# Attention phase: one shared seven-bank PSUM ring for the max-pass scores, the exp-pass scores and the small transposes and denominators, with reciprocal slices placed after either kind of score

A Trainium2 kernel in raw Bass, reviewed for correctness before it was run.

## The reference

~~~python
import numpy as np
import jax
import jax.numpy as jnp
def _softmax(x, axis=-1):
    return jax.nn.softmax(x, axis=axis)
def _gelu(x):
    return jax.nn.gelu(x, approximate=True)
def _silu(x):
    return jax.nn.silu(x)
def _sigmoid(x):
    return jax.nn.sigmoid(x)
def _layernorm(x, axis=-1, eps=1e-05):
    m = jnp.mean(x, axis=axis, keepdims=True)
    v = jnp.var(x, axis=axis, keepdims=True)
    return (x - m) / jnp.sqrt(v + eps)
def _scatter_add(tgt, idx, src, axis=0):
    return tgt.at[idx].add(src)
def _segment_sum(src, seg, n):
    return jax.ops.segment_sum(src, seg, n)
kernel_name = 'mk_seq_preln_d1_jaxref_r4_bfd567'
def setup_inputs(seed: int=0):
    np.random.seed(seed)
    _w = jnp.asarray
    def _L0_attn_setup():
        import jax, jax.numpy as jnp
        import numpy as np
        EMBED = 512
        D_COMPR = 128
        D_ROPE = 128
        N_HEADS = 8
        HEAD_DIM = D_COMPR // N_HEADS
        B, S = (4, 512)
        def _lin(x, w, b):
            return jnp.einsum('bsi,oi->bso', x, w) + b
        def _rope_emb(seq_len):
            inv_freq = 1.0 / 10000.0 ** (jnp.arange(0, D_ROPE, 2, dtype=jnp.float32) / D_ROPE)
            t = jnp.arange(seq_len, dtype=jnp.float32)
            freqs = jnp.einsum('i,j->ij', t, inv_freq)
            return jnp.concatenate([freqs, freqs], axis=-1)
        def _apply_rope(x, emb):
            cos, sin = (jnp.cos(emb), jnp.sin(emb))
            x1, x2 = jnp.split(x, 2, axis=-1)
            rot = jnp.concatenate([-x2, x1], axis=-1)
            return x * cos + rot * sin
        key = jax.random.key(seed)
        ks = jax.random.split(key, 20)
        sc = 0.02
        inp = {'x': jax.random.normal(ks[0], (B, S, EMBED), dtype=jnp.float32)}
        def w(k, o, i):
            return jax.random.normal(k, (o, i), dtype=jnp.float32) * sc
        inp['CQ_w'] = w(ks[1], D_COMPR, EMBED)
        inp['CQ_b'] = jnp.zeros((D_COMPR,), jnp.float32)
        inp['CQC_w'] = w(ks[2], D_COMPR - D_ROPE, D_COMPR)
        inp['CQC_b'] = jnp.zeros((D_COMPR - D_ROPE,), jnp.float32)
        inp['CQR_w'] = w(ks[3], D_ROPE, EMBED)
        inp['CQR_b'] = jnp.zeros((D_ROPE,), jnp.float32)
        inp['CKV_w'] = w(ks[4], D_COMPR, EMBED)
        inp['CKV_b'] = jnp.zeros((D_COMPR,), jnp.float32)
        inp['CKR_w'] = w(ks[5], D_ROPE, EMBED)
        inp['CKR_b'] = jnp.zeros((D_ROPE,), jnp.float32)
        inp['CKC_w'] = w(ks[6], D_COMPR - D_ROPE, D_COMPR)
        inp['CKC_b'] = jnp.zeros((D_COMPR - D_ROPE,), jnp.float32)
        inp['CV_w'] = w(ks[7], D_COMPR, D_COMPR)
        inp['CV_b'] = jnp.zeros((D_COMPR,), jnp.float32)
        inp['OUT_w'] = w(ks[8], EMBED, D_COMPR)
        inp['OUT_b'] = jnp.zeros((EMBED,), jnp.float32)
        return inp
    _L0_attn_in = _L0_attn_setup()
    def _L0_ffn_setup():
        import jax, jax.numpy as jnp
        import numpy as np
        B, S, D = (2, 512, 512)
        E, H, TOP_K = (8, 352, 2)
        SH = 352
        ROUTED_SCALE = 2.5
        key = jax.random.key(seed)
        ks = jax.random.split(key, 8)
        std = 0.02
        return {'x': jax.random.normal(ks[0], (B, S, D), jnp.float32), 'gate_w': jax.random.normal(ks[1], (E, D), jnp.float32) * std, 'w1': jax.random.normal(ks[2], (E, D, H), jnp.float32) * std, 'w3': jax.random.normal(ks[3], (E, D, H), jnp.float32) * std, 'w2': jax.random.normal(ks[4], (E, H, D), jnp.float32) * std, 'sw1': jax.random.normal(ks[5], (D, SH), jnp.float32) * std, 'sw3': jax.random.normal(ks[6], (D, SH), jnp.float32) * std, 'sw2': jax.random.normal(ks[7], (SH, D), jnp.float32) * std}
    _L0_ffn_in = _L0_ffn_setup()
    _d = {'L0_attn_x': _L0_attn_in['x'], 'L0_attn_CQ_w': _L0_attn_in['CQ_w'], 'L0_attn_CQ_b': _L0_attn_in['CQ_b'], 'L0_attn_CQC_w': _L0_attn_in['CQC_w'], 'L0_attn_CQC_b': _L0_attn_in['CQC_b'], 'L0_attn_CQR_w': _L0_attn_in['CQR_w'], 'L0_attn_CQR_b': _L0_attn_in['CQR_b'], 'L0_attn_CKV_w': _L0_attn_in['CKV_w'], 'L0_attn_CKV_b': _L0_attn_in['CKV_b'], 'L0_attn_CKR_w': _L0_attn_in['CKR_w'], 'L0_attn_CKR_b': _L0_attn_in['CKR_b'], 'L0_attn_CKC_w': _L0_attn_in['CKC_w'], 'L0_attn_CKC_b': _L0_attn_in['CKC_b'], 'L0_attn_CV_w': _L0_attn_in['CV_w'], 'L0_attn_CV_b': _L0_attn_in['CV_b'], 'L0_attn_OUT_w': _L0_attn_in['OUT_w'], 'L0_attn_OUT_b': _L0_attn_in['OUT_b'], 'L0_ffn_gate_w': _L0_ffn_in['gate_w'], 'L0_ffn_w1': _L0_ffn_in['w1'], 'L0_ffn_w2': _L0_ffn_in['w2'], 'L0_ffn_w3': _L0_ffn_in['w3'], 'L0_ffn_sw1': _L0_ffn_in['sw1'], 'L0_ffn_sw2': _L0_ffn_in['sw2'], 'L0_ffn_sw3': _L0_ffn_in['sw3']}
    _x0 = _d['L0_attn_x']
    _d['L0_attn_x'] = jax.random.normal(jax.random.fold_in(jax.random.key(seed), 1), (2, 2048, 512), dtype=_x0.dtype)
    del _x0
    return _d
def reference(L0_attn_x, L0_attn_CQ_w, L0_attn_CQ_b, L0_attn_CQC_w, L0_attn_CQC_b, L0_attn_CQR_w, L0_attn_CQR_b, L0_attn_CKV_w, L0_attn_CKV_b, L0_attn_CKR_w, L0_attn_CKR_b, L0_attn_CKC_w, L0_attn_CKC_b, L0_attn_CV_w, L0_attn_CV_b, L0_attn_OUT_w, L0_attn_OUT_b, L0_ffn_gate_w, L0_ffn_w1, L0_ffn_w2, L0_ffn_w3, L0_ffn_sw1, L0_ffn_sw2, L0_ffn_sw3):
    def _L0_attn_ref(x, CQ_w, CQ_b, CQC_w, CQC_b, CQR_w, CQR_b, CKV_w, CKV_b, CKR_w, CKR_b, CKC_w, CKC_b, CV_w, CV_b, OUT_w, OUT_b):
        import jax, jax.numpy as jnp
        import numpy as np
        EMBED = 512
        D_COMPR = 128
        D_ROPE = 128
        N_HEADS = 8
        HEAD_DIM = D_COMPR // N_HEADS
        B, S = (4, 512)
        def _lin(x, w, b):
            return jnp.einsum('bsi,oi->bso', x, w) + b
        def _rope_emb(seq_len):
            inv_freq = 1.0 / 10000.0 ** (jnp.arange(0, D_ROPE, 2, dtype=jnp.float32) / D_ROPE)
            t = jnp.arange(seq_len, dtype=jnp.float32)
            freqs = jnp.einsum('i,j->ij', t, inv_freq)
            return jnp.concatenate([freqs, freqs], axis=-1)
        def _apply_rope(x, emb):
            cos, sin = (jnp.cos(emb), jnp.sin(emb))
            x1, x2 = jnp.split(x, 2, axis=-1)
            rot = jnp.concatenate([-x2, x1], axis=-1)
            return x * cos + rot * sin
        b, s, _ = x.shape
        gelu = lambda t: jax.nn.gelu(t, approximate=False)
        cq = gelu(_lin(x, CQ_w, CQ_b))
        cqc = _lin(cq, CQC_w, CQC_b)
        cqr = _lin(x, CQR_w, CQR_b)
        ckv = gelu(_lin(x, CKV_w, CKV_b))
        ckr = _lin(x, CKR_w, CKR_b)
        ckc = _lin(ckv, CKC_w, CKC_b)
        emb = _rope_emb(s)
        cqr = _apply_rope(cqr, emb)
        ckr = _apply_rope(ckr, emb)
        Q = gelu(jnp.concatenate([cqc, cqr], axis=-1))
        K = gelu(jnp.concatenate([ckc, ckr], axis=-1))
        V = _lin(ckv, CV_w, CV_b)
        Q = Q.reshape(b, s, N_HEADS, HEAD_DIM).transpose(0, 2, 1, 3)
        K = K.reshape(b, s, N_HEADS, HEAD_DIM).transpose(0, 2, 1, 3)
        V = V.reshape(b, s, N_HEADS, HEAD_DIM).transpose(0, 2, 1, 3)
        scale = 1.0 / np.sqrt(HEAD_DIM).astype(np.float32)
        scores = jnp.einsum('bhqd,bhkd->bhqk', Q, K) * scale
        causal = jnp.triu(jnp.ones((s, s), dtype=bool), k=1)
        scores = jnp.where(causal[None, None], -jnp.inf, scores)
        attn = jax.nn.softmax(scores, axis=-1)
        out = jnp.einsum('bhqk,bhkd->bhqd', attn, V)
        out = out.transpose(0, 2, 1, 3).reshape(b, s, D_COMPR)
        return _lin(out, OUT_w, OUT_b)
    def _L0_ffn_ref(x, gate_w, w1, w2, w3, sw1, sw2, sw3):
        import jax, jax.numpy as jnp
        import numpy as np
        B, S, D = (2, 512, 512)
        E, H, TOP_K = (8, 352, 2)
        SH = 352
        ROUTED_SCALE = 2.5
        b, s, d = x.shape
        xt = x.reshape(b * s, d)
        scores = jax.nn.sigmoid(xt @ gate_w.T)
        top_scores, top_idx = jax.lax.top_k(scores, TOP_K)
        top_scores = top_scores / (jnp.sum(top_scores, axis=-1, keepdims=True) + 1e-20)
        top_scores = top_scores * ROUTED_SCALE
        combine = jnp.sum(jax.nn.one_hot(top_idx, E, dtype=xt.dtype) * top_scores[..., None], axis=1)
        h = jnp.einsum('td,edh->eth', xt, w1)
        u = jnp.einsum('td,edh->eth', xt, w3)
        y = jnp.einsum('eth,ehd->etd', jax.nn.silu(h) * u, w2)
        routed = jnp.einsum('etd,te->td', y, combine)
        shared = jax.nn.silu(xt @ sw1) * (xt @ sw3) @ sw2
        return (routed + shared).reshape(b, s, d)
    x = L0_attn_x
    x = x + _L0_attn_ref(_layernorm(x, axis=-1), L0_attn_CQ_w, L0_attn_CQ_b, L0_attn_CQC_w, L0_attn_CQC_b, L0_attn_CQR_w, L0_attn_CQR_b, L0_attn_CKV_w, L0_attn_CKV_b, L0_attn_CKR_w, L0_attn_CKR_b, L0_attn_CKC_w, L0_attn_CKC_b, L0_attn_CV_w, L0_attn_CV_b, L0_attn_OUT_w, L0_attn_OUT_b)
    x = x + _L0_ffn_ref(_layernorm(x, axis=-1), L0_ffn_gate_w, L0_ffn_w1, L0_ffn_w2, L0_ffn_w3, L0_ffn_sw1, L0_ffn_sw2, L0_ffn_sw3)
    return x
_drawn_inputs = setup_inputs
def setup_inputs(seed=0):
    import zlib
    import numpy as np
    out = dict(_drawn_inputs(seed))
    spreads = {'L0_attn_CQ_b': (0.0, 0.1),
     'L0_attn_CQR_b': (0.0, 0.8),
     'L0_attn_CKV_b': (0.0, 0.8),
     'L0_attn_CKR_b': (0.0, 0.8),
     'L0_attn_CV_b': (0.0, 0.332),
     'L0_attn_OUT_b': (0.0, 0.1)}
    factors = {'L0_attn_CQR_w': 8.0, 'L0_attn_CKV_w': 8.0, 'L0_attn_CKR_w': 8.0, 'L0_attn_CV_w': 7.888}
    for name, (base, spread) in spreads.items():
        noise = np.random.default_rng([zlib.crc32(name.encode()), seed]).standard_normal(out[name].shape)
        drawn = base * np.exp(spread * noise) if base else spread * noise
        out[name] = jnp.asarray(drawn.astype(out[name].dtype))
    for name, factor in factors.items():
        out[name] = (out[name] * factor).astype(out[name].dtype)
    return out
~~~

## The kernel before

This version passed the check below.

Parts that the change does not touch are left out, as marked.

~~~python
import numpy as np
import concourse.bass as bass
from concourse import mybir
from contextlib import ExitStack
B, S, D = 2, 2048, 512
T = B * S
C = 128
NH, HD = 8, 16
E, H = 8, 352
TOP_K, ROUTED_SCALE = 2, 2.5
P = 128
DC = D // P
NT = T // P
TB = S // P
CH = 512
NCH = T // CH
CT = CH // P
QC = S // CH
HC = -(-H // P)
HP = HC * P
HL = H - (HC - 1) * P
G = 4
NG = NH // G
VW = 32
NB = TOP_K * T // P + E - 1
NU = B * NG
NA, NBK = 3, 3
TERMS = [(0, 0), (0, 1), (1, 0), (1, 1), (0, 2), (2, 0)]
KR = len(TERMS) * HD
KM = KR + 3
N_RC = 4
EPS = 1e-5
NEG = -1e30
fp32, bf16, fp16, i32 = mybir.dt.float32, mybir.dt.bfloat16, mybir.dt.float16, mybir.dt.int32
ALU = mybir.AluOpType
ACT = mybir.ActivationFunctionType
AX = mybir.AxisListType
CONST = {}
_at = 0
for _n, _w in (("ident", P), ("iota_p", P), ("iota_b", NB), ("rev8", NT * E), ("iota_be", NB * E),
               ("token", TOP_K * NT), ("spare_row", 1), ("den", P)):
    CONST[_n] = (_at, _at + _w)
    _at += _w
CONST_W = _at
CB = {n: (i * P, (i + 1) * P) for i, n in enumerate(("ident", "mask", "mask_t", "before", "ones"))}
def constants():
    c = np.zeros((P, CONST_W), np.float32)
    put = lambda n, v: c.__setitem__((slice(None), slice(*CONST[n])), v)
    put("ident", np.eye(P))
    put("iota_p", np.arange(P)[None])
    put("iota_b", np.arange(NB)[None])
    put("rev8", np.tile(E - np.arange(E), NT)[None])
    put("iota_be", np.repeat(np.arange(NB), E)[None])
    put("token", np.tile(np.arange(NT) * P, TOP_K)[None] + np.arange(P)[:, None] - T)
    put("spare_row", T + np.arange(P)[:, None])
    den = np.zeros((P, P), np.float32)
    for j in range(G):
        den[j * VW + HD, j * VW:(j + 1) * VW] = 1
    put("den", den)
    cb = np.zeros((P, 5 * P), np.float32)
    cb[:, 0:P] = np.eye(P)
    cb[:, P:2 * P] = np.where(np.arange(P)[None] > np.arange(P)[:, None], NEG, 0)
    cb[:, 2 * P:3 * P] = np.where(np.arange(P)[:, None] > np.arange(P)[None], NEG, 0)
    cb[:, 3 * P:4 * P] = np.arange(P)[:, None] < np.arange(P)[None]
    cb[:, 4 * P:5 * P] = 1
    inv = 1.0 / 10000.0 ** (np.arange(0, C, 2, dtype=np.float32) / np.float32(C))
    f = np.arange(S, dtype=np.float32)[None] * inv.astype(np.float32)[:, None]
    f = np.concatenate([f, f]).astype(np.float64)
    sin = np.sin(f)
# ... lines 70 to 80 left out
def attention_plan():
    chunks = [(u, c if u % 2 == 0 else QC - 1 - c) for u in range(NU) for c in range(QC)]
    a_items, b_items, size = [], [], []
    for n, (un, c) in enumerate(chunks):
# ... lines 85 to 91 left out
        for kt in range(last + 1):
            w = CH - max(kt - c * CT, 0) * P
            for j in range(G):
                b_items.append((w, ("B", n, un, c, kt, j)))
                if j == 1 and kt:
                    b_items.append((0, ("PV", n, un, c, kt - 1)))
                if j == 1 and kt == 0 and n:
                    b_items.append((0, ("PV", n - 1, *chunks[n - 1], (chunks[n - 1][1] + 1) * CT - 1)))
            if kt == 0 and n:
                b_items.append((0, ("OC", n - 1, *chunks[n - 1])))
    n = len(chunks) - 1
    b_items += [(0, ("PV", n, *chunks[n], (chunks[n][1] + 1) * CT - 1)), (0, ("OC", n, *chunks[n]))]
    to_rows, to_b, to_out = 2600, 5 * 1024, 1500
    lag = max(size) + to_b + to_rows
    plan, due = [], []
    done = {"a": 0, "b": 0}
    def emit(w, item, side):
        plan.append(item)
        done[side] += w
        while due and due[0][0] <= done["a"] + done["b"]:
            plan.append(due.pop(0)[1])
    def later(distance, item):
        due.append((done["a"] + done["b"] + distance, item))
        due.sort(key=lambda x: x[0])
    at = 0
    for w, item in b_items:
        while at < len(a_items) and done["a"] < done["b"] + lag:
            emit(*a_items[at], "a")
            n = a_items[at][1][1]
            at += 1
            if at == len(a_items) or a_items[at][1][1] != n:
                plan.append(("NP", n, *chunks[n]))
                later(to_rows, ("TR", n, *chunks[n]))
        emit(w, item, "b")
        if item[0] == "OC":
            later(to_out, ("OT", *item[1:]))
    plan += [x[1] for x in due]
    spread, left = [], []
    for x, item in enumerate(plan):
        if item[0] in ("TR", "OT"):
            spread += left
            left = []
        spread.append(item)
        if item[0] == "OT":
            left = [("RC", item[1], q) for q in range(N_RC)]
        elif left and item[0] == "A":
            spread.append(left.pop(0))
        if not any(y[0] == "A" for y in plan[x:]):
            spread += left
            left = []
    return chunks, spread + left
def program(nc, io):
    ctx = ExitStack()
    with ctx:
        sb = lambda name, shape, dt=fp32: ctx.enter_context(nc.sbuf_tensor(name, shape, dt))
        sem = lambda name: ctx.enter_context(nc.semaphore(name))
        dram = lambda name, shape, dt=fp32: nc.dram_tensor(name, shape, dt, kind="Internal").ap()
        qk_parts = dram("qk_parts", [2, 3, C, T], bf16)
        v_rows = dram("v_rows", [T, NH * VW])
        attn_cols = dram("attn_cols", [C, T])
        xn2_rows = dram("xn2_rows", [T + P, D])
        const = sb("const", [P, CONST_W])
        constb = sb("constb", [P, 5 * P], bf16)
        cf = lambda n: const[:, CONST[n][0]:CONST[n][1]]
        cbf = lambda n: constb[:, CB[n][0]:CB[n][1]]
        ident, identb = cf("ident"), cbf("ident")
        out_wt = sb("out_wt", [P, D])
        out_b = sb("out_b", [P, D])
# ... lines 160 to 168 left out
        def carve(words, dt=fp32):
            a = arena[:, cursor[0]:cursor[0] + words]
            cursor[0] += words
            assert cursor[0] <= sh_at
            return a if dt is fp32 else a.bitcast(dt)
        rope = carve(2 * S).rearrange("p (a n) -> p a n", a=2)
        x_in = [carve(CT * D).rearrange("p (t n) -> p t n", t=CT) for _ in range(2)]
        xn_t = [carve(DC * CH).rearrange("p (c n) -> p c n", c=DC) for _ in range(2)]
        gel = [carve(CH) for _ in range(3)]
        rot = [carve(CH) for _ in range(2)]
        rest, rest_k = carve(CH), carve(CH)
        parts = [carve(2 * 3 * CH // 2, bf16).rearrange("p (a b n) -> p a b n", a=2, b=3) for _ in range(2)]
        v_out = [carve(CT * NH * VW).rearrange("p (t h w) -> p t h w", t=CT, h=NH) for _ in range(2)]
        w_in = carve(3 * D).rearrange("p (a n) -> p a n", a=3)
# ... lines 183 to 199 left out
        PS = 2 * G
        probs = carve(PS * CH).rearrange("p (s n) -> p s n", s=PS)
        o_sb = [carve(CH) for _ in range(2)]
        n_sb = [carve(CH) for _ in range(2)]
        inv_den = carve(CH)
        assert cursor[0] <= beside
        b_proj = sb("b_proj", [P, 3])
# ... lines 207 to 210 left out
        N_NORM = 14
# ... lines 212 to 218 left out
        XR = 8
# ... lines 220 to 227 left out
        sel_b = sb("sel_b", [P, NT * E], bf16)
        GR = 4
        x1f, oh_at = x1[:, :, :].rearrange("p a n -> p (a n)"), 6 * NT * E
        oh_row = x1f[:, oh_at:oh_at + 2 * GR * P].rearrange("p (k r n) -> p k r n", k=2, r=GR)
        oh_at += 2 * GR * P
        oh_blk = x1f[:, oh_at:oh_at + 2 * GR * 2 * NB].rearrange("p (k r a n) -> p k r a n", k=2, r=GR, a=2)
        token_rel = sb("token_rel", [P, TOP_K * NT])
        w_slot = sb("w_slot", [P, NB])
        per_e = sb("per_e", [P, 5 * E])
        per_ei = sb("per_ei", [P, E], i32)
        per_s = sb("per_s", [P, 6 * NT])
        slot_f = sb("slot_f", [P, 3, TOP_K * NT])
        slot_t = sb("slot_t", [P, TOP_K * NT], i32)
        eid_f = sb("eid_f", [1, NB])
        psum = ctx.enter_context(nc.psum_tensor("psum", [P, 8, 512], fp32))
        m_bank = psum[0:3 * G, 7, 0:CH // 2].bitcast(bf16)
        s_c = sem("constants_loaded")
        s_cb = sem("bfloat16_constants_ready")
        s_pw = sem("projection_weights_loaded")
        N_PW = 11
        s_rld = sem("rope_loaded")
        s_wt, s_wte = sem("weights_transposed"), sem("weights_t_ready")
        s_x = [sem(f"x_loaded_{i}") for i in range(2)]
        s_ln = sem("ln_chain")
        s_xn = sem("xn_ready")
        s_xt, s_xte = sem("xn_transposed"), sem("xn_t_ready")
        s_pc, s_pq, s_pk = sem("kv_projected"), sem("q_projected"), sem("k_projected")
        s_gc = sem("kv_gelu_ready")
        s_vp = sem("v_projected")
        s_half = sem("rope_halves_ready")
        s_rope = sem("rope_ready")
        s_gel = sem("qk_gelu_ready")
        s_split = sem("split_chain")
        s_parts, s_parts_k, s_split_k = sem("q_parts_ready"), sem("k_parts_ready"), sem("k_split_chain")
        s_vout = sem("v_ready")
        s_vpad = sem("v_pad_set")
        s_pst = [sem(f"parts_stored_{i}") for i in range(2)]
        s_kone = sem("k_ones_set")
        s_stack = [sem(f"stacks_loaded_{g}") for g in range(NG)]
        N_STACK = 2 * len(TERMS)
        s_vld = [sem(f"values_loaded_{g}") for g in range(NG)]
        s_a, s_ar = sem("a_scores_ready"), sem("a_scores_used")
        s_npc, s_np = sem("max_chain"), sem("max_parts_ready")
        s_b, s_e = sem("b_scores_ready"), sem("probs_ready")
        s_pv = sem("pv_groups_done")
        s_oe = sem("chunk_output_copied")
        s_m, s_me = sem("misc_bank_ready"), sem("misc_bank_used")
        s_mld = [sem(f"max_rows_loaded_{i}") for i in range(2)]
        s_att = sem("attention_chunks_ready")
# ... lines 277 to 280 left out
        def pipe(tag):
            names = ("xg_ready", "xt", "xte", "up", "silu", "a", "at", "ate", "dn", "ye", "rows_0", "rows_1",
                     "stored_0", "stored_1")
            return {x: sem(f"{tag}_{x}") for x in names}
        sh, ro = pipe("shared"), pipe("routed")
        s_xr = [sem(f"x_row_loaded_{i}") for i in range(XR)]
        s_ac = [sem(f"attention_tile_loaded_{i}") for i in range(2)]
        s_op, s_x1 = sem("out_projected"), sem("x1_ready")
        s_fl = sem("front_chain")
        s_xns = [sem(f"xn2_stored_{i}") for i in range(2)]
        s_lg, s_sig = sem("logits_ready"), sem("sigmoid_ready")
        s_r = sem("route_chain")
        s_sel, s_cnt = sem("selected_ready"), sem("counts_ready")
        s_oh, s_ohp = sem("one_hot_ready"), sem("one_hot_used")
        s_idx = sem("indices_ready")
        s_cur, s_curs = sem("gather_indices_copied"), sem("scatter_indices_copied")
        chunks, plan = attention_plan()
        NS = len(chunks)
        n_a, n_b, n_pv = (sum(x[0] == w for x in plan) for w in ("A", "B", "PV"))
        misc = [x[:2] for x in plan if x[0] in ("TR", "OT")]
        N_MISC = len(misc)
        x_chunk = io["x"].rearrange("(n t p) d -> n p t d", t=CT, p=P)
        rows = lambda a, n: a[bass.ds(n * P, P), :]
        v_tiles = v_rows.rearrange("(t p) w -> p t w", p=P)
        used = lambda n, k: 8 * (n - k % 2)
        w1_rows, w3_rows, w2_rows = (io[w].rearrange("e r n -> (e r) n") for w in ("w1", "w3", "w2"))
        used_x = lambda n, k: 16 // XR * (n - k % XR)
        def wait_apart(eng, s, value):
            value = value if isinstance(value, int) else eng.to_reg(value)
            eng.wait_ge(s_c, 32)
            eng.wait_ge(s, value)
        block = ctx.enter_context(nc.Block())
        @block.sync
        def _(sp):
            sp.dma_start(const[:, :], io["const"]).then_inc(s_c, 16)
            sp.dma_start(constb_in, io["constb"]).then_inc(s_c, 16)
            for a, n in enumerate(("wq", "wk", "wc")):
                sp.dma_start(w_in[:, a, :], io[n]).then_inc(s_pw, 16)
            sp.dma_start(cv_w, io["wv"]).then_inc(s_pw, 16)
            sp.dma_start(out_w, io["wo"].rearrange("(c p) n -> p c n", p=P)).then_inc(s_pw, 16)
            sp.dma_start(gate_w[0:E, :], io["gate"]).then_inc(s_pw, 16)
            for a, n in enumerate(("bq", "bk", "bc")):
                sp.dma_start(b_proj[:, a:a + 1], io[n].rearrange("(p a) -> p a", a=1)).then_inc(s_pw, 16)
            sp.dma_start(b_v[:, :], io["bv"].rearrange("(a n) -> a n", a=1).broadcast_to([P, C])).then_inc(s_pw, 16)
# ... lines 325 to 329 left out
            def load_unit(u):
                b, g = u // NG, u % NG
                for which, stack in enumerate((stack_q[g], stack_k[g])):
                    for r, term in enumerate(TERMS):
                        src = qk_parts[which, term[which], g * G * HD:(g + 1) * G * HD, b * S:(b + 1) * S]
                        sp.dma_start(stack[r * HD:(r + 1) * HD, :, :],
# ... lines 336 to 342 left out
            def projections(n, k):
                if k < NCH - 2:
                    load_x(n + 2, k + 2)
                if k == NCH - 2:
                    for i in range(2):
                        sp.wait_ge(s_pst[i], 16 * 3 * (NCH - 2) // 2)
                    load_unit(0)
                sp.wait_ge(s_vout, n + 1)
                sp.dma_start(v_tiles[:, bass.ds(n * CT, CT)],
                             v_out[k % 2].rearrange("p t h w -> p t (h w)")).then_inc(s_pst[k % 2], 16)
# ... lines 353 to 365 left out
            for i in range(2):
                sp.wait_ge(s_pst[i], 16 * 3 * NCH // 2)
            for k in range(XR - 1):
                sp.dma_start(x1[:, k, :], rows(io["x"], k)).then_inc(s_xr[k], 16)
            load_values(0)
            load_unit(1)
            for item in plan:
                if item[0] == "TR":
                    _, n, u, c = item
                    sp.wait_ge(s_me, misc.index(("TR", n)) + 1)
                    sp.dma_start(stack_q[u % NG][KR:KM, :, c * CH:(c + 1) * CH],
                                 m_rows[n % 2][0:3 * G, :]).then_inc(s_mld[n % 2], 16)
                if item[0] == "OT":
                    _, n, u, c = item
# ... lines 380 to 400 left out
            def store_y(ss, dst, n, k):
                sp.wait_ge(ss["ye"], n + 1)
                sp.dma_start(rows(dst, n), y_sb[:, k % 2, :]).then_inc(ss[f"stored_{k % 2}"], 16)
            def load_expert(n, part):
                u13 = arena[:, bass.ds(n * (W13 * E // NT), W13)].rearrange("p (c n) -> p c n", c=DC)
                u2 = arena[:, bass.ds(n * (W2 * E // NT) + E * W13, W2)].rearrange("p (c n) -> p c n", c=HC)
                d, h = D * E // NT, H * E // NT
                room, rows_of = (
# ... lines 409 to 411 left out
                    (u2[0:HL, HC - 1, :], w2_rows[bass.ds(n * h + (HC - 1) * P, HL), :]))[part]
                sp.dma_start(room, rows_of).then_inc(s_w, 16)
            def shared(n, k):
                if k < NT - 3:
# ... lines 416 to 431 left out
        def _(pool):
# ... lines 433 to 457 left out
            for i in range(2):
                pool.wait_ge(s_pst[i], 16 * 3 * NCH // 2)
            for g in range(1, NG):
                nc.gpsimd.memset(stack_k[g][KR:KM], 1.0).then_inc(s_kone, 1)
# ... lines 462 to 499 left out
        def _(act):
# ... lines 501 to 516 left out
            def projections(n, k):
                act.wait_ge(s_pc, n + 1)
                if k >= 1:
                    act.wait_ge(s_vp, n)
                nc.scalar.activation(gel[2], psum[:, 6, :], ACT.Gelu, bias=b_proj[:, 2:3]).then_inc(s_gc, 1)
                if k < NCH - 1:
                    xt_copy(n + 1, k + 1)
                for a in range(2):
                    act.wait_ge(s_rope, 2 * n + a + 1)
                    if k >= 1:
                        act.wait_ge((s_parts, s_parts_k)[a], n)
                    nc.scalar.activation(gel[a], rot[a], ACT.Gelu).then_inc(s_gel, 1)
            xt_copy(0, 0)
            run_steps(act, NCH, projections)
            at_b = at_pv = 0
            for item in plan:
                if item[0] == "B":
                    _, n, un, c, kt, j = item
                    d = max(kt - c * CT, 0)
                    act.wait_ge(s_b, at_b + 1)
                    if at_b >= PS:
                        act.wait_ge(s_pv, at_b // G - 1)
                    nc.scalar.activation(probs[:, at_b % PS, d * P:], psum[:, NA + at_b % NBK, 0:CH - d * P], ACT.Exp,
                                         scale=float(HD) ** -0.5).then_inc(s_e, 1)
                    at_b += 1
                if item[0] == "PV":
                    at_pv += 1
                if item[0] == "OC":
                    n = item[1]
                    act.wait_ge(s_pv, at_pv)
                    if n >= 2:
                        act.wait_ge(s_att, n - 1)
                    nc.scalar.copy(o_sb[n % 2], psum[:, 6, :]).then_inc(s_oe, 1)
            act.wait_ge(s_pv, n_pv)
            act.wait_ge(s_att, NS)
            def experts(ss, count, u):
                def xt_copy(n, k):
                    act.wait_ge(ss["xt"], n + 1)
# ... lines 555 to 577 left out
            experts(ro, NB, 2)
        @block.tensor
        def _(pe):
            pe.wait_ge(s_c, 32)
# ... lines 582 to 586 left out
            for c in range(DC):
                i = nc.tensor.transpose(psum[:, 3, c * P:(c + 1) * P], out_w[:, c, :], ident)
            i.then_inc(s_wt, 1)
            nc.tensor.transpose(psum[:, 4, 0:C], cv_w, ident).then_inc(s_wt, 1)
            for c in range(DC):
                i = nc.tensor.transpose(psum[:, 4, C + c * E:C + (c + 1) * E], gate_w[0:E, c * P:(c + 1) * P], ident[0:E, 0:E])
            i.then_inc(s_wt, 1)
            def transposes(n, k):
# ... lines 595 to 597 left out
                for c in range(DC):
                    for t in range(CT):
                        i = nc.tensor.transpose(psum[:, c, t * P:(t + 1) * P], x_in[k % 2][:, t, c * P:(c + 1) * P], ident)
                i.then_inc(s_xt, 1)
            def projections(n, k):
                pe.wait_ge(s_xte, n + 1)
                for which, bank, done in ((2, 6, s_pc), (0, 4, s_pq), (1, 5, s_pk)):
                    if k >= 1 and which == 2:
                        pe.wait_ge(s_gc, n)
                    elif k >= 1:
                        pe.wait_ge(s_rope, 2 * n - 1 + which)
                    for c in range(DC):
                        i = nc.tensor.matmul(psum[:, bank, :], w_t[:, which, c, :], xn_t[k % 2][:, c, :],
                                             start=c == 0, stop=c == DC - 1)
                    i.then_inc(done, 1)
                if k < NCH - 1:
                    transposes(n + 1, k + 1)
                pe.wait_ge(s_gc, n + 1)
                if k >= 1:
                    pe.wait_ge(s_vout, n)
                for t in range(CT):
                    i = nc.tensor.matmul(psum[:, 7, t * P:(t + 1) * P], gel[2][:, t * P:(t + 1) * P], cv_t, start=True, stop=True)
                i.then_inc(s_vp, 1)
            pe.wait_ge(s_wte, 6)
            transposes(0, 0)
            run_steps(pe, NCH, projections)
            pe.wait_ge(s_cb, 1)
            pe.wait_ge(s_xte, NCH)
            at_a = at_b = at_pv = at_m = 0
            for item in plan:
                if item[0] == "A":
                    _, n, un, c, i, j, u = item
                    g = un % NG
                    if i == j == u == 0:
                        pe.wait_ge(s_stack[g], (un // NG + 1) * (16 * N_STACK))
                    qt = c * CT + i
                    if at_a >= NA:
                        pe.wait_ge(s_ar, at_a - NA + 1)
                    bank = at_a % NA
                    k0 = CH * u
                    w = min(CH, (qt + 1) * P - k0)
                    diagonal = u == c
                    ins = nc.tensor.matmul(psum[:, bank, 0:w], stack_q[g][0:KR, j, qt * P:(qt + 1) * P],
                                           stack_k[g][0:KR, j, k0:k0 + w], start=True, stop=not diagonal)
                    if diagonal:
                        ins = nc.tensor.matmul(psum[:, bank, w - P:w], identb, cbf("mask"), start=False, stop=True)
                    ins.then_inc(s_a, 1)
                    at_a += 1
                if item[0] == "B":
                    _, n, un, c, kt, j = item
                    g = un % NG
                    if at_b == 0:
                        pe.wait_ge(s_kone, NG)
                    if kt == j == 0:
                        pe.wait_ge(s_mld[n % 2], 16 * (n // 2 + 1))
                    d = max(kt - c * CT, 0)
                    if at_b >= NBK:
                        pe.wait_ge(s_e, at_b - NBK + 1)
                    bank = NA + at_b % NBK
                    diagonal = kt >= c * CT
                    ins = nc.tensor.matmul(psum[:, bank, 0:CH - d * P], stack_k[g][0:KM, j, kt * P:(kt + 1) * P],
                                           stack_q[g][0:KM, j, c * CH + d * P:(c + 1) * CH], start=True, stop=not diagonal)
                    if diagonal:
                        ins = nc.tensor.matmul(psum[:, bank, 0:P], identb, cbf("mask_t"), start=False, stop=True)
                    ins.then_inc(s_b, 1)
                    at_b += 1
                if item[0] == "PV":
                    _, n, un, c, kt = item
                    g = un % NG
                    last = (c + 1) * CT - 1
                    d = max(kt - c * CT, 0)
                    if kt == 0 and n >= 1:
                        pe.wait_ge(s_oe, n)
                    if kt == 0 and n % QC == 0:
                        pe.wait_ge(s_vld[g], 16 * (un // NG + 1))
                    pe.wait_ge(s_e, (at_pv + 1) * G)
                    for j in range(G):
                        ins = nc.tensor.matmul(psum[VW * j:VW * (j + 1), 6, d * P:], v_sb[g][:, kt, j, :],
                                               probs[:, (at_pv * G + j) % PS, d * P:], start=kt == 0, stop=kt == last)
                    ins.then_inc(s_pv, 1)
                    at_pv += 1
                if item[0] in ("TR", "OT"):
                    n = item[1]
                    if at_m == 0:
                        pe.wait_ge(s_vout, NCH)
                        pe.wait_ge(s_rope, 2 * NCH)
                    if at_m >= 1:
                        pe.wait_ge(s_me, at_m)
                    at_m += 1
                if item[0] == "TR":
                    pe.wait_ge(s_np, n + 1)
                    for i in range(CT):
                        ins = nc.tensor.transpose(m_bank[:, i * P:(i + 1) * P], m_parts[n % 2][:, i * 3 * G:(i + 1) * 3 * G], identb)
                    ins.then_inc(s_m, 1)
                if item[0] == "OT":
                    pe.wait_ge(s_oe, n + 1)
                    nc.tensor.matmul(psum[:, 7, :], cf("den"), o_sb[n % 2], start=True, stop=True).then_inc(s_m, 1)
            pe.wait_ge(s_ar, n_a)
            pe.wait_ge(s_e, n_b)
            pe.wait_ge(s_oe, NS)
            pe.wait_ge(s_me, N_MISC)
            def experts(ss, count, shared, u):
                def front(n, k):
                    pe.wait_ge(s_ac[k % 2], used(n, k) + 16)
                    if k >= 1:
                        pe.wait_ge(s_x1, n)
                    nc.tensor.matmul(psum[:, 7, :], attn_cur[:, k % 2, :], out_wt[:, :], start=True, stop=True).then_inc(s_op, 1)
                def xt(n, k):
                    if shared:
                        pe.wait_ge(ss["xg_ready"], n + 1)
                    else:
                        pe.wait_ge(ss[f"rows_{k % 2}"], used(n, k) + 16)
                    if k >= 1:
                        pe.wait_ge(ss["xte"], n)
                    for c in range(DC):
                        i = nc.tensor.transpose(psum[:, 0, c * P:(c + 1) * P], xg[:, k % 2, c * P:(c + 1) * P], ident)
                    i.then_inc(ss["xt"], 1)
                def at(n, k):
# ... lines 716 to 718 left out
                    for c in range(HC):
                        i = nc.tensor.transpose(psum[:, 5, c * P:(c + 1) * P], act_sb[:, k % 2, c * P:(c + 1) * P], ident)
                    i.then_inc(ss["at"], 1)
                def up(n, k, e):
                    pe.wait_ge(ss["xte"], n + 1)
                    if k >= 2:
                        pe.wait_ge(ss["a"], n - 1)
                        if shared:
                            pe.wait_ge(s_lg, n - 1)
                    for q, bank in enumerate((1, 3)):
                        for c in range(DC):
                            if shared:
                                rhs = sh13[:, c, (0, H + E)[q]:(H + E, 2 * H + E)[q]]
                            else:
                                rhs = w13[:, bass.ds(e, 1), c, q * H:(q + 1) * H].rearrange("p a n -> p (a n)")
                            w = H + E if shared and q == 0 else H
                            i = nc.tensor.matmul(psum[:, bank + k % 2, 0:w], xg_t[:, k % 2, c, :], rhs, start=c == 0, stop=c == DC - 1)
                    i.then_inc(ss["up"], 1)
# ... lines 737 to 767 left out
            nc.tensor.matmul(psum[:, 7, 0:NT * E], cbf("before"), sel_b[:, :], start=True, stop=True)
            nc.tensor.matmul(psum[:, 7, NT * E:], cbf("ones"), sel_b[:, :], start=True, stop=True).then_inc(s_cnt, 1)
            def one_hot(n, k):
                pe.wait_ge(s_oh, n + 1)
# ... lines 772 to 780 left out
        def _(dve):
            def link(ins, s, value):
                ins.then_inc(s, 1)
                dve.wait_ge(s, value)
            def norm_stats(tiles, s, at):
# ... lines 786 to 810 left out
            def projections(n, k):
# ... lines 812 to 814 left out
                half = C // 2
                for a, (bank, done) in enumerate(((4, s_pq), (5, s_pk))):
                    dve.wait_ge(done, n + 1)
                    if a == 1:
                        dve.wait_ge(s_rope, 2 * n + 1)
                    elif k >= 1:
                        dve.wait_ge(s_parts, n)
                    if k >= 1:
                        dve.wait_ge(s_gel, 2 * n - 1 + a)
                    nc.vector.scalar_tensor_tensor(rot[a], psum[:, bank, :], b_proj[:, a:a + 1], rope[:, 0, at], ALU.add, ALU.mult)
                    nc.vector.scalar_tensor_tensor(rest[0:half, :], psum[half:C, bank, :], b_proj[half:C, a:a + 1],
                                                   rope[half:C, 1, at], ALU.add, ALU.mult)
                    link(nc.vector.scalar_tensor_tensor(rest[half:C, :], psum[0:half, bank, :], b_proj[0:half, a:a + 1],
                                                        rope[0:half, 1, at], ALU.add, ALU.mult), s_half, 2 * n + a + 1)
                    nc.vector.tensor_tensor(rot[a], rot[a], rest, ALU.add).then_inc(s_rope, 1)
                dve.wait_ge(s_vp, n + 1)
                if k >= 2:
                    dve.wait_ge(s_pst[k % 2], 3 * used(n, k))
                for t in range(CT):
                    i = nc.vector.tensor_tensor(v_out[k % 2][:, t, :, 0:HD],
                                                psum[:, 7, t * P:(t + 1) * P].rearrange("p (h w) -> p h w", h=NH),
                                                b_v[:, :].rearrange("p (h w) -> p h w", h=NH), ALU.add)
                i.then_inc(s_vout, 1)
                dve.wait_ge(s_gel, 2 * n + 1)
                dve.wait_ge(s_rope, 2 * n + 2)
                pt = parts[k % 2]
                link(nc.vector.tensor_copy(pt[:, 0, 0, :], gel[0]), s_split, 3 * n + 1)
                link(nc.vector.tensor_tensor(rest, gel[0], pt[:, 0, 0, :], ALU.subtract), s_split, 3 * n + 2)
                link(nc.vector.tensor_copy(pt[:, 0, 1, :], rest), s_split, 3 * n + 3)
                nc.vector.tensor_tensor(pt[:, 0, 2, :], rest, pt[:, 0, 1, :], ALU.subtract).then_inc(s_parts, 1)
            dve.wait_ge(s_c, 32)
            nc.vector.tensor_copy(constb[:, :], constb_in).then_inc(s_cb, 1)
            dve.wait_ge(s_pw, 16 * N_PW)
            dve.wait_ge(s_vpad, 4)
            norm(0, 0)
            dve.wait_ge(s_rld, 16)
            run_steps(dve, NCH, projections)
            at_a = at_m = links = 0
            n_links = 4 * NS
            for item in plan:
                if item[0] == "A":
                    _, n, un, c, i, j, u = item
                    w = min(CH, (c * CT + i + 1) * P - CH * u)
                    dve.wait_ge(s_a, at_a + 1)
                    nc.vector.tensor_reduce(m_raw[:, n % 2, u, i, j:j + 1], psum[:, at_a % NA, 0:w], AX.X, ALU.max).then_inc(s_ar, 1)
                    at_a += 1
                if item[0] == "NP":
                    _, n, un, c = item
                    dve.wait_ge(s_ar, at_a)
                    raw = m_raw[:, n % 2, 0:c + 1].rearrange("p u i j -> p i j u")
                    mp = m_parts[n % 2].rearrange("p (i a j) -> p a i j", a=3, j=G)
                    at = links
                    link(nc.vector.tensor_reduce(m_neg, raw, AX.X, ALU.max), s_npc, at + 1)
                    link(nc.vector.tensor_scalar(mp[:, 0], m_neg, -1.0, None, ALU.mult), s_npc, at + 2)
                    link(nc.vector.scalar_tensor_tensor(m_rest, m_neg, -1.0, mp[:, 0], ALU.mult, ALU.subtract), s_npc, at + 3)
                    link(nc.vector.tensor_copy(mp[:, 1], m_rest), s_npc, at + 4)
                    nc.vector.tensor_tensor(mp[:, 2], m_rest, mp[:, 1], ALU.subtract).then_inc(s_np, 1)
                    links += 4
                if item[0] in ("TR", "OT"):
                    at_m += 1
                if item[0] == "TR":
                    n = item[1]
                    dve.wait_ge(s_m, at_m)
                    if n >= 2:
                        dve.wait_ge(s_mld[n % 2], 16 * (n // 2))
                    nc.vector.tensor_copy(m_rows[n % 2][0:3 * G, :], m_bank).then_inc(s_me, 1)
                if item[0] == "RC":
                    _, n, q = item
                    if q == 0:
                        dve.wait_ge(s_m, at_m)
                        if n >= 1:
                            dve.wait_ge(s_att, n)
                    part = slice(q * CH // N_RC, (q + 1) * CH // N_RC)
                    ins = nc.vector.reciprocal(inv_den[:, part], psum[:, 7, part])
                    if q == N_RC - 1:
                        link(ins, s_me, at_m)
                        if n >= 2:
                            dve.wait_ge(s_ast[n % 2], 16 * G * (n // 2))
                        nc.vector.tensor_tensor(n_sb[n % 2], o_sb[n % 2], inv_den, ALU.mult).then_inc(s_att, 1)
            dve.wait_ge(s_att, NS)
            for i in range(2):
                dve.wait_ge(s_mld[i], 16 * NS // 2)
                dve.wait_ge(s_ast[i], 16 * G * NS // 2)
            dve.wait_ge(s_zero, 1)
            dve.wait_ge(s_spare, 32)
            def experts(ss, count, shared, u):
                def front(n, k):
                    row = x1[:, k % XR, :]
                    dve.wait_ge(s_op, n + 1)
# ... lines 904 to 920 left out
                def y(n, k):
# ... lines 922 to 924 left out
                    if shared:
                        i = nc.vector.tensor_tensor(y_sb[:, k % 2, :], x1[:, k % XR, :], psum[:, 6, :], ALU.add)
                    else:
                        i = nc.vector.tensor_scalar(y_sb[:, k % 2, :], psum[:, 6, :], w_slot[:, bass.ds(n, 1)], None, ALU.mult)
                    i.then_inc(ss["ye"], 1)
# ... lines 930 to 943 left out
            r_at = [0]
            def step(ins):
                r_at[0] += 1
                link(ins, s_r, r_at[0])
# ... lines 948 to 1012 left out
            nc.vector.tensor_copy(w_slot[:, :], psum[:, 0, NB:2 * NB])
            nc.vector.tensor_scalar(idx_i[:, :], psum[:, 0, 0:NB], cf("spare_row"), None, ALU.add).then_inc(s_idx, 1)
            experts(ro, NB, False, 2)
_INS = {"L0_attn_x": "x", "L0_attn_CQR_w": "wq", "L0_attn_CQR_b": "bq", "L0_attn_CKR_w": "wk", "L0_attn_CKR_b": "bk",
# ... lines 1017 to 1019 left out
def kernel(**inputs):
# ... lines 1021 to 1026 left out
    io = {n: nc.dram_tensor(f"in_{n}", a.shape, mybir.dt.from_np(a.dtype), kind="ExternalInput").ap() for n, a in arrays.items()}
    io["out"] = nc.dram_tensor("out_rows", [T + P, D], fp32, kind="ExternalOutput").ap()
# ... lines 1029 to 1032 left out
~~~

## The change

The separate PSUM rings for the A scores (three banks), the B scores (three banks) and the TR/OT work (one bank) become a single ring over banks 0–5 and 7, handed out in plan order. `bank_order` computes, for each plan item, its bank and the item that held that bank before it, so TensorE waits only for that item's consumer. Scores can then run further ahead of VectorE and ScalarE whenever one kind of work dominates. The four reciprocal slices of an output chunk may now follow B items as well as A items, so the OT bank comes free sooner.

~~~diff
--- before.py
+++ after.py
@@ -23,9 +23,9 @@
 NG = NH // G
 VW = 32
 NB = TOP_K * T // P + E - 1
 NU = B * NG
-NA, NBK = 3, 3
+RING = (0, 1, 2, 3, 4, 5, 7)
 TERMS = [(0, 0), (0, 1), (1, 0), (1, 1), (0, 2), (2, 0)]
 KR = len(TERMS) * HD
 KM = KR + 3
 N_RC = 4
@@ -133,14 +133,26 @@
             left = []
         spread.append(item)
         if item[0] == "OT":
             left = [("RC", item[1], q) for q in range(N_RC)]
-        elif left and item[0] == "A":
+        elif left and item[0] in ("A", "B"):
             spread.append(left.pop(0))
         if not any(y[0] == "A" for y in plan[x:]):
             spread += left
             left = []
     return chunks, spread + left
+def bank_order(plan):
+    seen, room, history = {"A": 0, "B": 0, "M": 0}, [], []
+    for item in plan:
+        kind = {"A": "A", "B": "B", "TR": "M", "OT": "M"}.get(item[0])
+        if kind is None:
+            room.append(None)
+            continue
+        at = len(history)
+        room.append((RING[at % len(RING)], history[at - len(RING)] if at >= len(RING) else None))
+        seen[kind] += 1
+        history.append((kind, seen[kind]))
+    return room
 def program(nc, io):
     ctx = ExitStack()
     with ctx:
         sb = lambda name, shape, dt=fp32: ctx.enter_context(nc.sbuf_tensor(name, shape, dt))
@@ -239,9 +251,9 @@
         slot_f = sb("slot_f", [P, 3, TOP_K * NT])
         slot_t = sb("slot_t", [P, TOP_K * NT], i32)
         eid_f = sb("eid_f", [1, NB])
         psum = ctx.enter_context(nc.psum_tensor("psum", [P, 8, 512], fp32))
-        m_bank = psum[0:3 * G, 7, 0:CH // 2].bitcast(bf16)
+        m_bank = lambda bank: psum[0:3 * G, bank, 0:CH // 2].bitcast(bf16)
         s_c = sem("constants_loaded")
         s_cb = sem("bfloat16_constants_ready")
         s_pw = sem("projection_weights_loaded")
         N_PW = 11
@@ -294,8 +306,10 @@
         s_oh, s_ohp = sem("one_hot_ready"), sem("one_hot_used")
         s_idx = sem("indices_ready")
         s_cur, s_curs = sem("gather_indices_copied"), sem("scatter_indices_copied")
         chunks, plan = attention_plan()
+        room = bank_order(plan)
+        released = {"A": s_ar, "B": s_e, "M": s_me}
         NS = len(chunks)
         n_a, n_b, n_pv = (sum(x[0] == w for x in plan) for w in ("A", "B", "PV"))
         misc = [x[:2] for x in plan if x[0] in ("TR", "OT")]
         N_MISC = len(misc)
@@ -528,16 +542,16 @@
                     nc.scalar.activation(gel[a], rot[a], ACT.Gelu).then_inc(s_gel, 1)
             xt_copy(0, 0)
             run_steps(act, NCH, projections)
             at_b = at_pv = 0
-            for item in plan:
+            for at, item in enumerate(plan):
                 if item[0] == "B":
                     _, n, un, c, kt, j = item
                     d = max(kt - c * CT, 0)
                     act.wait_ge(s_b, at_b + 1)
                     if at_b >= PS:
                         act.wait_ge(s_pv, at_b // G - 1)
-                    nc.scalar.activation(probs[:, at_b % PS, d * P:], psum[:, NA + at_b % NBK, 0:CH - d * P], ACT.Exp,
+                    nc.scalar.activation(probs[:, at_b % PS, d * P:], psum[:, room[at][0], 0:CH - d * P], ACT.Exp,
                                          scale=float(HD) ** -0.5).then_inc(s_e, 1)
                     at_b += 1
                 if item[0] == "PV":
                     at_pv += 1
@@ -622,19 +636,23 @@
             transposes(0, 0)
             run_steps(pe, NCH, projections)
             pe.wait_ge(s_cb, 1)
             pe.wait_ge(s_xte, NCH)
-            at_a = at_b = at_pv = at_m = 0
-            for item in plan:
+            at_a = at_b = at_pv = 0
+            for at, item in enumerate(plan):
+                if room[at]:
+                    bank, before = room[at]
+                    if before is None and bank in (4, 7):
+                        pe.wait_ge(s_vout, NCH)
+                        pe.wait_ge(s_rope, 2 * NCH)
+                    if before:
+                        pe.wait_ge(released[before[0]], before[1])
                 if item[0] == "A":
                     _, n, un, c, i, j, u = item
                     g = un % NG
                     if i == j == u == 0:
                         pe.wait_ge(s_stack[g], (un // NG + 1) * (16 * N_STACK))
                     qt = c * CT + i
-                    if at_a >= NA:
-                        pe.wait_ge(s_ar, at_a - NA + 1)
-                    bank = at_a % NA
                     k0 = CH * u
                     w = min(CH, (qt + 1) * P - k0)
                     diagonal = u == c
                     ins = nc.tensor.matmul(psum[:, bank, 0:w], stack_q[g][0:KR, j, qt * P:(qt + 1) * P],
@@ -650,11 +668,8 @@
                         pe.wait_ge(s_kone, NG)
                     if kt == j == 0:
                         pe.wait_ge(s_mld[n % 2], 16 * (n // 2 + 1))
                     d = max(kt - c * CT, 0)
-                    if at_b >= NBK:
-                        pe.wait_ge(s_e, at_b - NBK + 1)
-                    bank = NA + at_b % NBK
                     diagonal = kt >= c * CT
                     ins = nc.tensor.matmul(psum[:, bank, 0:CH - d * P], stack_k[g][0:KM, j, kt * P:(kt + 1) * P],
                                            stack_q[g][0:KM, j, c * CH + d * P:(c + 1) * CH], start=True, stop=not diagonal)
                     if diagonal:
@@ -675,24 +690,17 @@
                         ins = nc.tensor.matmul(psum[VW * j:VW * (j + 1), 6, d * P:], v_sb[g][:, kt, j, :],
                                                probs[:, (at_pv * G + j) % PS, d * P:], start=kt == 0, stop=kt == last)
                     ins.then_inc(s_pv, 1)
                     at_pv += 1
-                if item[0] in ("TR", "OT"):
-                    n = item[1]
-                    if at_m == 0:
-                        pe.wait_ge(s_vout, NCH)
-                        pe.wait_ge(s_rope, 2 * NCH)
-                    if at_m >= 1:
-                        pe.wait_ge(s_me, at_m)
-                    at_m += 1
+                n = item[1]
                 if item[0] == "TR":
                     pe.wait_ge(s_np, n + 1)
                     for i in range(CT):
-                        ins = nc.tensor.transpose(m_bank[:, i * P:(i + 1) * P], m_parts[n % 2][:, i * 3 * G:(i + 1) * 3 * G], identb)
+                        ins = nc.tensor.transpose(m_bank(bank)[:, i * P:(i + 1) * P], m_parts[n % 2][:, i * 3 * G:(i + 1) * 3 * G], identb)
                     ins.then_inc(s_m, 1)
                 if item[0] == "OT":
                     pe.wait_ge(s_oe, n + 1)
-                    nc.tensor.matmul(psum[:, 7, :], cf("den"), o_sb[n % 2], start=True, stop=True).then_inc(s_m, 1)
+                    nc.tensor.matmul(psum[:, bank, :], cf("den"), o_sb[n % 2], start=True, stop=True).then_inc(s_m, 1)
             pe.wait_ge(s_ar, n_a)
             pe.wait_ge(s_e, n_b)
             pe.wait_ge(s_oe, NS)
             pe.wait_ge(s_me, N_MISC)
@@ -850,14 +858,14 @@
             dve.wait_ge(s_rld, 16)
             run_steps(dve, NCH, projections)
             at_a = at_m = links = 0
             n_links = 4 * NS
-            for item in plan:
+            for place, item in enumerate(plan):
                 if item[0] == "A":
                     _, n, un, c, i, j, u = item
                     w = min(CH, (c * CT + i + 1) * P - CH * u)
                     dve.wait_ge(s_a, at_a + 1)
-                    nc.vector.tensor_reduce(m_raw[:, n % 2, u, i, j:j + 1], psum[:, at_a % NA, 0:w], AX.X, ALU.max).then_inc(s_ar, 1)
+                    nc.vector.tensor_reduce(m_raw[:, n % 2, u, i, j:j + 1], psum[:, room[place][0], 0:w], AX.X, ALU.max).then_inc(s_ar, 1)
                     at_a += 1
                 if item[0] == "NP":
                     _, n, un, c = item
                     dve.wait_ge(s_ar, at_a)
@@ -871,22 +879,23 @@
                     nc.vector.tensor_tensor(mp[:, 2], m_rest, mp[:, 1], ALU.subtract).then_inc(s_np, 1)
                     links += 4
                 if item[0] in ("TR", "OT"):
                     at_m += 1
+                    bank = room[place][0]
                 if item[0] == "TR":
                     n = item[1]
                     dve.wait_ge(s_m, at_m)
                     if n >= 2:
                         dve.wait_ge(s_mld[n % 2], 16 * (n // 2))
-                    nc.vector.tensor_copy(m_rows[n % 2][0:3 * G, :], m_bank).then_inc(s_me, 1)
+                    nc.vector.tensor_copy(m_rows[n % 2][0:3 * G, :], m_bank(bank)).then_inc(s_me, 1)
                 if item[0] == "RC":
                     _, n, q = item
                     if q == 0:
                         dve.wait_ge(s_m, at_m)
                         if n >= 1:
                             dve.wait_ge(s_att, n)
                     part = slice(q * CH // N_RC, (q + 1) * CH // N_RC)
-                    ins = nc.vector.reciprocal(inv_den[:, part], psum[:, 7, part])
+                    ins = nc.vector.reciprocal(inv_den[:, part], psum[:, bank, part])
                     if q == N_RC - 1:
                         link(ins, s_me, at_m)
                         if n >= 2:
                             dve.wait_ge(s_ast[n % 2], 16 * G * (n // 2))
~~~

## The check

The check is the build for the chip, then a run in the instruction-level simulator with its race detector on. The run must end, and the outputs must be finite and agree with the reference within bounds. The ways it can end:

A. it passes
B. a data race: two accesses to the same memory (SBUF, PSUM or DRAM) that nothing orders, a PSUM bank conflict among them
C. a semaphore race: a wait that different increments can meet, or an increment or clear that is not ordered with a wait and can change what the wait sees
D. deadlock or hang: instructions wait on each other for ever, whether the build finds the cycle, the simulator stops, or the run times out
E. NaN or inf turns up in an output or on the way
F. wrong values: finite, but they differ from the reference by more than the check allows
G. a read of memory that was never written or still holds another tile's data, or an access out of bounds
H. the build refuses the kernel: no space, an operand or instruction that the hardware rules do not allow, or a check of the builder such as low-precision accumulation
I. the chip stops the program with an error

## The review, before the run

**Bank assignment.** TensorE, ScalarE and VectorE all index the same `room` list with the position in the same `plan`, so producer and consumer agree on the bank. `RC` and `NP` items get `None` and consume no slot. Bank 6 is absent from `RING` and stays with PV and OC under `s_oe`/`s_pv`, as before.

**Reuse of a bank.** Before item `at` writes, TensorE runs `pe.wait_ge(released[before[0]], before[1])` for item `at-7`.
- `seen` is incremented before it is appended, so the count is one-based.
- The k-th A is released by the k-th `s_ar`, incremented on the `tensor_reduce`.
- The k-th B is released by the k-th `s_e`, incremented on the Exp.
- The k-th M is released by the k-th `s_me`.

Each of these semaphores has a single incrementing engine working in plan order. The totals are 640 A, 640 B and 32 M, which match the final drains on `n_a`, `n_b` and `N_MISC`.

**The M count, least trusted.** TR releases at its `tensor_copy`, but OT releases only at the fourth RC. VectorE reads the bank through the variable `bank`, set by the latest TR or OT. If another M item came between an OT and its RCs, both the bank and the count would be wrong. `attention_plan` does `spread += left` before appending any TR or OT, so all four RCs precede the next M. The tail flush and `spread + left` keep that property.

**Deadlock through a late OT release.** RCs follow the next four A/B items at the latest, or come earlier if an M or the tail flushes them. The first item that waits for the OT's bank is the seventh ring item after it. To reach the fourth RC, VectorE needs only A items among those four, which TensorE has already issued.

**Other crossings.**
- An A may now wait on `s_e`. The Exp waits for `s_pv >= at_b // G - 1`, a PV earlier in the plan.
- OC(n) waits for `s_att >= n - 1`. OT(n-2) lies 1500 columns after OC(n-2), and a chunk holds at least 5120 B columns, so it comes earlier.
- `s_mld` and `s_ast` follow earlier TR/OT transfers.

Every visible wait points back in the plan. Only RC positions changed, so the order of A, B, PV, TR, OC and OT is the old one.

**First use after the projections.** Chunk 0 has 16 A items, so the first seven ring items are all A.
- Banks 0–3 held the x transposes, and `pe.wait_ge(s_xte, NCH)` precedes the loop. Bank 3 is newly used this early, and the same wait covers it.
- Bank 4 is slot 4. There TensorE waits for `s_vout >= NCH` and `s_rope >= 2 * NCH`.
- The last rope increment follows the reads of banks 4 and 5, so bank 5 in slot 5 is safe by TensorE's order.
- Bank 7 repeats the wait.

**Waits removed.** The old `s_ar`, `s_e` and `s_me` waits guarded only banks. `probs` keeps `s_pv` and `s_e`. `o_sb` keeps `s_att`, `inv_den` keeps `s_att >= n`, and `m_rows` keeps `s_mld`.

**PSUM written-bits.** Each new occupant opens with `start=True` or a transpose. The Trainium skill's PSUM page says a first matmul clears the bits of the whole bank over the quadrants it writes, so an old TR or diagonal group leaves nothing that can accumulate. Old bank 7 already alternated bf16 transposes with an fp32 matmul.

**End of phase.** The drains on `s_ar`, `s_e`, `s_oe` and `s_me` precede the expert stages, so every ring bank is free.

**Names and shapes.** `m_bank` is called at both visible uses. VectorE uses `place` because NP rebinds `at`. The `room` inside `load_expert` is local. A hidden use of `NA`, `NBK` or the old `m_bank` would break the build, but none is visible. Widths, scales and dtypes are unchanged, so the numerics are too.

Chances: A 89%, B 3%, C 1%, D 3%, E 0.5%, F 1.5%, G 0.5%, H 1%, I 0.5%.
Forecast: A

## The result

The version passed the check. It also gave the right result on a Trainium2 chip.

## An earlier try

An earlier version of this change deadlocked:

~~~text
DeadlockException: Deadlock detected!
simulate(): machine quiescent with 52 timeline(s) still parked — deadlock:
  core 0 I-10395: parked on SemWait { wait: SyncWait { sync_type: semaphore, id: 133, ant_name: Some("a_scores_ready"), wait_mode: sem_ge_imm, wait_value: Some(142), wait_reg: None }, receive_overhead_ns: 7 }
  core 0 I-10396: parked on DeviceAcquire { device: Engine { engine: DVE, component: WAIT_STAGE }, role: OTHER, parts: DeviceParts { mask: 65535, mode: 0 } }
  core 0 I-10398: parked on DeviceAcquire { device: Engine { engine: DVE, component: WAIT_STAGE }, role: OTHER, parts: DeviceParts { mask: 65535, mode: 0 } }
  core 0 I-10400: parked on DeviceAcquire { device: Engine { engine: DVE, component: WAIT_STAGE }, role: OTHER, parts: DeviceParts { mask: 65535, mode: 0 } }
  core 0 I-10402: parked on DeviceAcquire { device: Engine { engine: DVE, component: WAIT_STAGE }, role: OTHER, parts: DeviceParts { mask: 65535, mode: 0 } }
  core 0 I-10404: parked on DeviceAcquire { device: Engine { engine: DVE, component: WAIT_STAGE }, role: OTHER, parts: DeviceParts { mask: 65535, mode: 0 } }
[cut]
~~~

From that version to this one:

~~~diff
--- before.py
+++ after.py
@@ -128,19 +128,19 @@
     plan += [x[1] for x in due]
     spread, left = [], []
     for x, item in enumerate(plan):
         if item[0] in ("TR", "OT"):
             spread += left
             left = []
         spread.append(item)
         if item[0] == "OT":
             left = [("RC", item[1], q) for q in range(N_RC)]
-        elif left and item[0] == "A":
+        elif left and item[0] in ("A", "B"):
             spread.append(left.pop(0))
         if not any(y[0] == "A" for y in plan[x:]):
             spread += left
             left = []
     return chunks, spread + left
 def bank_order(plan):
     seen, room, history = {"A": 0, "B": 0, "M": 0}, [], []
     for item in plan:
         kind = {"A": "A", "B": "B", "TR": "M", "OT": "M"}.get(item[0])
~~~

## Why

The riskiest place is the release of an OT's bank. The earlier try shows how it can fail. Apart from the `elif`, the code before and after that repair is the same.

**The deadlock in the earlier try.** The code there read `elif left and item[0] == "A":`, so the four RC slices needed four A items after their OT, unless a TR, an OT or the end of the A items flushed them first. The OT's bank is released only by the last slice, through `link(ins, s_me, at_m)`. With the shared ring, the seventh ring item after the OT waits for that release:
- `room.append((RING[at % len(RING)], history[at - len(RING)] ...))` sets this up.
- `pe.wait_ge(released[before[0]], before[1])` carries it out.

If A and B items alternate as `B A B A B A B A`, the fourth A is the eighth ring item. The seventh, a B, already waits for the OT.

In code order come the OT, then the seventh ring item X where TensorE waits, then an A at or behind X, then the RC that releases the bank. TensorE stands at X and waits for that RC. VectorE is the holder and reaches the RC only after that A's `dve.wait_ge(s_a, at_a + 1)`. TensorE would issue that A only at X or later, so neither moves.

The tool text fits: VectorE is parked on `a_scores_ready` with value 142, which is the trip with `at_a` equal to 141. The instructions behind it are parked on the DVE wait stage.

**Why this version ends.** With `item[0] in ("A", "B")`, the fourth RC follows the fourth A or B after the OT. If a TR or OT comes sooner, `spread += left` puts the remaining slices ahead of it, and once no A is left it puts them in at once. At most four ring items therefore lie between an OT and its release, and the first wait is at the seventh. VectorE does nothing at a B item, so of these ring items only the A items hold it, and TensorE issues those before X. By the same count `N_RC` could be six with seven banks, but seven would bring the cycle back where the seventh item is an A (not run).

The version before the change could place slices by A items alone because M work had its own bank. There TensorE waited on `s_me` at the next M, ahead of which the slices are flushed, and in the drain after the plan, but at no A or B item.

**Which bank an RC reads.** VectorE takes it from `bank = room[place][0]`, set at the latest TR or OT. The flush before each TR or OT keeps that the right OT. Without it, a TR between an OT and its slices would give the slices the wrong bank and the wrong `at_m` (not run).

**First use of a bank.** Banks 0 to 3 are covered by `pe.wait_ge(s_xte, NCH)`. Banks 4 and 7 take `if before is None and bank in (4, 7)`. Bank 5 comes after bank 4 in TensorE's order. Without the 4 in that list, a score could land in bank 4 while VectorE still reads the last projection (not run).

**Release counts.** `seen[kind] += 1` before the append makes the counts one-based, and each of `s_ar`, `s_e` and `s_me` is raised by one engine in plan order.

**Not settled.** The log is cut before any TensorE entry, so X and its OT are not shown. The lines that build the A list are left out, so the OT cannot be counted out either. No timing is given, so the value of the larger ring is open.

## On a chip

The result states that this version also gave the right result on a Trainium2 chip, but nothing shown says how many runs that was or under what timing. The Trainium skill's PSUM page says that two engines on one bank and quadrant at the same time raise an error and can spoil data. The ring's freedom from that rests on the code's semaphores, which are attached to the engine instructions themselves.

## The review in hindsight

The forecast of A was right. The deciding step is the paragraph on a late OT release: "The first item that waits for the OT's bank is the seventh ring item after it. To reach the fourth RC, VectorE needs only A items among those four, which TensorE has already issued."

That sets four against seven and asks which A items VectorE must pass first. The earlier try failed on exactly this comparison, because its slices counted A items alone.

The check on M items was equally needed. The review found that `spread += left` runs before any TR or OT is appended, which keeps both VectorE's `bank` and its `at_m` tied to the right OT.

It also followed the first use of banks 3, 4, 5 and 7 to lines that order it. The evidence shows no real flaw in the argument.

## What to carry to other kernels

When separate buffer rings are merged into one, recount every release that happens later than the item which took the slot. The release must lie, in its engine's order, ahead of anything that depends on the first item to need the slot again. Count that distance in items of the whole ring, not of one kind: here four slices placed by A items alone deadlocked, and the same four placed by A or B items passed. Work that was free to drift while it had a bank of its own may lose that freedom in a shared ring.
